# Value-bias handling in the second attention layer, its result count per pass, and the routing stage's semaphore list

A Trainium2 kernel in raw Bass, reviewed for correctness before it was run.

## The reference

~~~python
import numpy as np
import jax
import jax.numpy as jnp
def _softmax(x, axis=-1):
    return jax.nn.softmax(x, axis=axis)
def _gelu(x):
    return jax.nn.gelu(x, approximate=True)
def _silu(x):
    return jax.nn.silu(x)
def _sigmoid(x):
    return jax.nn.sigmoid(x)
def _layernorm(x, axis=-1, eps=1e-05):
    m = jnp.mean(x, axis=axis, keepdims=True)
    v = jnp.var(x, axis=axis, keepdims=True)
    return (x - m) / jnp.sqrt(v + eps)
def _scatter_add(tgt, idx, src, axis=0):
    return tgt.at[idx].add(src)
def _segment_sum(src, seg, n):
    return jax.ops.segment_sum(src, seg, n)
kernel_name = 'mk_flamingo_gated_d2_seqx_r2_78be30'
def setup_inputs(seed: int=0):
    np.random.seed(seed)
    _w = jnp.asarray
    def _rec_inputs():
        import jax
        import jax.numpy as jnp
        _rk = jax.random.key(seed)
        x = -0.0002928 + 1 * jax.random.normal(jax.random.fold_in(_rk, 1), (8, 100, 512), jnp.float32)
        _lenS = 100 - jax.random.randint(jax.random.fold_in(_rk, 7), (8,), 0, max(1, 100 // 4) + 1, jnp.int32)
        _lenS2 = 722 - jax.random.randint(jax.random.fold_in(_rk, 8), (8,), 0, max(1, 722 // 4) + 1, jnp.int32)
        _ctx_1024P = jax.random.normal(jax.random.fold_in(_rk, 11), (8, 16, 512), jnp.float32)
        _ctx_1024c = jax.random.dirichlet(jax.random.fold_in(_rk, 511), 0.3 * jnp.ones((16,), jnp.float32), (8, 722))
        _ctx_1024t = jnp.einsum('bsk,bkd->bsd', _ctx_1024c, _ctx_1024P)
        _ctx_1024t = _ctx_1024t * jax.lax.rsqrt(jnp.mean(jnp.square(_ctx_1024t)) + 1e-12) * 0.953939
        ctx_1024 = 4.13588e-05 + 0.999923 * (_ctx_1024t + 0.3 * jax.random.normal(jax.random.fold_in(_rk, 611), (8, 722, 512), jnp.float32))
        _g = jax.random.normal(jax.random.fold_in(_rk, 9001), (2, 2), jnp.float32)
        _g = jnp.sign(_g) * jnp.maximum(jnp.abs(_g), 1.0) + (_g == 0) * 1.0
        g_xattn = _g[0]
        g_ffn = _g[1]
        return (x, ctx_1024, g_xattn, g_ffn)
    x, ctx_1024, g_xattn, g_ffn = _rec_inputs()
    def _L0_xattn_setup():
        import jax, jax.numpy as jnp
        import numpy as np
        D_MODEL = 512
        NUM_HEADS = 16
        DEPTH = D_MODEL // NUM_HEADS
        B, LQ, LKV = (4, 512, 1024)
        def _xavier(key, shape):
            fan_in, fan_out = (shape[1], shape[0])
            limit = float(np.sqrt(6.0 / (fan_in + fan_out)))
            return jax.random.uniform(key, shape, jnp.float32, -limit, limit)
        def _split_heads(x, b):
            return x.reshape(b, -1, NUM_HEADS, DEPTH).transpose(0, 2, 1, 3)
        key = jax.random.key(seed)
        ks = jax.random.split(key, 6)
        return {'query': jax.random.normal(ks[0], (B, LQ, D_MODEL), jnp.float32), 'value': jax.random.normal(ks[1], (B, LKV, D_MODEL), jnp.float32), 'wq_w': _xavier(ks[2], (D_MODEL, D_MODEL)), 'wk_w': _xavier(ks[3], (D_MODEL, D_MODEL)), 'wv_w': _xavier(ks[4], (D_MODEL, D_MODEL)), 'dense_w': _xavier(ks[5], (D_MODEL, D_MODEL)), 'wq_b': jnp.zeros((D_MODEL,), jnp.float32), 'wk_b': jnp.zeros((D_MODEL,), jnp.float32), 'wv_b': jnp.zeros((D_MODEL,), jnp.float32), 'dense_b': jnp.zeros((D_MODEL,), jnp.float32)}
    _L0_xattn_all = _L0_xattn_setup()
    _L0_xattn_in = {k: v for k, v in _L0_xattn_all.items() if k in ('wq_w', 'wk_w', 'wv_w', 'dense_w', 'wq_b', 'wk_b', 'wv_b', 'dense_b')}
    del _L0_xattn_all
    def _L0_ffn_setup():
        import jax, jax.numpy as jnp
        import numpy as np
        HIDDEN = 512
        INNER = 2048
        def _weight_quant(w):
            scale = 1.0 / jnp.clip(jnp.mean(jnp.abs(w)), 1e-05)
            wq = jnp.clip(jnp.round(w * scale), -1.0, 1.0) / scale
            return w + jax.lax.stop_gradient(wq - w)
        def _act_quant(x):
            scale = 127.0 / jnp.clip(jnp.max(jnp.abs(x), axis=-1, keepdims=True), 1e-05)
            xq = jnp.clip(jnp.round(x * scale), -128.0, 127.0) / scale
            return x + jax.lax.stop_gradient(xq - x)
        def _bitlinear(x, w):
            return jnp.einsum('bsi,oi->bso', _act_quant(x), _weight_quant(w))
        key = jax.random.key(seed)
        k0, k1, k2, k3 = jax.random.split(key, 4)
        x = jax.random.normal(k0, (4, 1024, HIDDEN), dtype=jnp.float32)
        w_gate = jax.random.normal(k1, (INNER, HIDDEN), dtype=jnp.float32) / np.sqrt(HIDDEN)
        w_up = jax.random.normal(k2, (INNER, HIDDEN), dtype=jnp.float32) / np.sqrt(HIDDEN)
        w_down = jax.random.normal(k3, (HIDDEN, INNER), dtype=jnp.float32) / np.sqrt(INNER)
        return {'x': x, 'w_gate': w_gate, 'w_up': w_up, 'w_down': w_down}
    _L0_ffn_all = _L0_ffn_setup()
    _L0_ffn_in = {k: v for k, v in _L0_ffn_all.items() if k in ('w_gate', 'w_up', 'w_down')}
    del _L0_ffn_all
    def _L1_xattn_setup():
        import jax, jax.numpy as jnp
        import numpy as np
        import math
        B, S, D, H = (1, 1024, 512, 16)
        DK = D // H
        DH = 64
        LOG_T_MIN = math.log(0.1)
        LOG_T_MAX = math.log(10.0)
        def _linear(x, W, b):
            return x @ W.T + b
        key = jax.random.key(seed)
        ks = jax.random.split(key, 20)
        p = 0.02
        return {'query': jax.random.normal(ks[0], (B, S, D), jnp.float32), 'key': jax.random.normal(ks[1], (B, S, D), jnp.float32), 'value': jax.random.normal(ks[2], (B, S, D), jnp.float32), 'Wq': jax.random.normal(ks[3], (D, D), jnp.float32) * p, 'bq': jax.random.normal(ks[4], (D,), jnp.float32) * p, 'Wk': jax.random.normal(ks[5], (D, D), jnp.float32) * p, 'bk': jax.random.normal(ks[6], (D,), jnp.float32) * p, 'Wv': jax.random.normal(ks[7], (D, D), jnp.float32) * p, 'bv': jax.random.normal(ks[8], (D,), jnp.float32) * p, 'Wo': jax.random.normal(ks[9], (D, D), jnp.float32) * p, 'bo': jax.random.normal(ks[10], (D,), jnp.float32) * p, 'w1': jax.random.normal(ks[11], (DH, 3), jnp.float32) * 0.3, 'b1': jax.random.normal(ks[12], (DH,), jnp.float32) * 0.1, 'w2': jax.random.normal(ks[13], (DH, DH), jnp.float32) * 0.1, 'b2': jax.random.normal(ks[14], (DH,), jnp.float32) * 0.1, 'w3': jax.random.normal(ks[15], (1, DH), jnp.float32) * 0.1, 'b3': jnp.full((1,), (LOG_T_MIN + LOG_T_MAX) / 2, jnp.float32)}
    _L1_xattn_all = _L1_xattn_setup()
    _L1_xattn_in = {k: v for k, v in _L1_xattn_all.items() if k in ('Wq', 'bq', 'Wk', 'bk', 'Wv', 'bv', 'Wo', 'bo', 'w1', 'b1', 'w2', 'b2', 'w3', 'b3')}
    del _L1_xattn_all
    def _L1_ffn_setup():
        import jax, jax.numpy as jnp
        import numpy as np
        CAPACITY = 2
        B, S, D, E, I = (4, 2048, 512, 8, 2048)
        key = jax.random.key(seed)
        k0, k1, k2, k3, k4 = jax.random.split(key, 5)
        x = jax.random.normal(k0, (B, S, D), dtype=jnp.float32)
        gate_w = jax.random.normal(k1, (E, D), dtype=jnp.float32) * 0.006
        w_gate = jax.random.normal(k2, (E, I, D), dtype=jnp.float32) * (1.0 / np.sqrt(D))
        w_up = jax.random.normal(k3, (E, I, D), dtype=jnp.float32) * (1.0 / np.sqrt(D))
        w_down = jax.random.normal(k4, (E, D, I), dtype=jnp.float32) * (1.0 / np.sqrt(I))
        return {'x': x, 'gate_w': gate_w, 'w_gate': w_gate, 'w_up': w_up, 'w_down': w_down}
    _L1_ffn_all = _L1_ffn_setup()
    _L1_ffn_in = {k: v for k, v in _L1_ffn_all.items() if k in ('gate_w', 'w_gate', 'w_up', 'w_down')}
    del _L1_ffn_all
    return {'x': x, 'ctx_1024': ctx_1024, 'g_xattn': g_xattn, 'g_ffn': g_ffn, 'L0_xattn_wq_w': _L0_xattn_in['wq_w'], 'L0_xattn_wk_w': _L0_xattn_in['wk_w'], 'L0_xattn_wv_w': _L0_xattn_in['wv_w'], 'L0_xattn_dense_w': _L0_xattn_in['dense_w'], 'L0_xattn_wq_b': _L0_xattn_in['wq_b'], 'L0_xattn_wk_b': _L0_xattn_in['wk_b'], 'L0_xattn_wv_b': _L0_xattn_in['wv_b'], 'L0_xattn_dense_b': _L0_xattn_in['dense_b'], 'L0_ffn_w_gate': _L0_ffn_in['w_gate'], 'L0_ffn_w_up': _L0_ffn_in['w_up'], 'L0_ffn_w_down': _L0_ffn_in['w_down'], 'L1_xattn_Wq': _L1_xattn_in['Wq'], 'L1_xattn_bq': _L1_xattn_in['bq'], 'L1_xattn_Wk': _L1_xattn_in['Wk'], 'L1_xattn_bk': _L1_xattn_in['bk'], 'L1_xattn_Wv': _L1_xattn_in['Wv'], 'L1_xattn_bv': _L1_xattn_in['bv'], 'L1_xattn_Wo': _L1_xattn_in['Wo'], 'L1_xattn_bo': _L1_xattn_in['bo'], 'L1_xattn_w1': _L1_xattn_in['w1'], 'L1_xattn_b1': _L1_xattn_in['b1'], 'L1_xattn_w2': _L1_xattn_in['w2'], 'L1_xattn_b2': _L1_xattn_in['b2'], 'L1_xattn_w3': _L1_xattn_in['w3'], 'L1_xattn_b3': _L1_xattn_in['b3'], 'L1_ffn_gate_w': _L1_ffn_in['gate_w'], 'L1_ffn_w_gate': _L1_ffn_in['w_gate'], 'L1_ffn_w_up': _L1_ffn_in['w_up'], 'L1_ffn_w_down': _L1_ffn_in['w_down']}
def reference(x, ctx_1024, g_xattn, g_ffn, L0_xattn_wq_w, L0_xattn_wk_w, L0_xattn_wv_w, L0_xattn_dense_w, L0_xattn_wq_b, L0_xattn_wk_b, L0_xattn_wv_b, L0_xattn_dense_b, L0_ffn_w_gate, L0_ffn_w_up, L0_ffn_w_down, L1_xattn_Wq, L1_xattn_bq, L1_xattn_Wk, L1_xattn_bk, L1_xattn_Wv, L1_xattn_bv, L1_xattn_Wo, L1_xattn_bo, L1_xattn_w1, L1_xattn_b1, L1_xattn_w2, L1_xattn_b2, L1_xattn_w3, L1_xattn_b3, L1_ffn_gate_w, L1_ffn_w_gate, L1_ffn_w_up, L1_ffn_w_down):
    import jax
    import jax.numpy as jnp
    def _L0_xattn_ref(query, value, wq_w, wk_w, wv_w, dense_w, wq_b, wk_b, wv_b, dense_b):
        import jax, jax.numpy as jnp
        import numpy as np
        D_MODEL = 512
        NUM_HEADS = 16
        DEPTH = D_MODEL // NUM_HEADS
        B, LQ, LKV = (4, 512, 1024)
        def _xavier(key, shape):
            fan_in, fan_out = (shape[1], shape[0])
            limit = float(np.sqrt(6.0 / (fan_in + fan_out)))
            return jax.random.uniform(key, shape, jnp.float32, -limit, limit)
        def _split_heads(x, b):
            return x.reshape(b, -1, NUM_HEADS, DEPTH).transpose(0, 2, 1, 3)
        b = query.shape[0]
        q = query @ wq_w.T + wq_b
        k = value @ wk_w.T + wk_b
        v = value @ wv_w.T + wv_b
        q = _split_heads(q, b)
        k = _split_heads(k, b)
        v = _split_heads(v, b)
        scale = jnp.sqrt(jnp.asarray(DEPTH, q.dtype))
        scores = jnp.einsum('bhqd,bhkd->bhqk', q, k) / scale
        attn = jax.nn.softmax(scores, axis=-1)
        ctx = jnp.einsum('bhqk,bhkd->bhqd', attn, v)
        ctx = ctx.transpose(0, 2, 1, 3).reshape(b, -1, D_MODEL)
        return ctx @ dense_w.T + dense_b
    def _L0_ffn_ref(x, w_gate, w_up, w_down):
        import jax, jax.numpy as jnp
        import numpy as np
        HIDDEN = 512
        INNER = 2048
        def _weight_quant(w):
            scale = 1.0 / jnp.clip(jnp.mean(jnp.abs(w)), 1e-05)
            wq = jnp.clip(jnp.round(w * scale), -1.0, 1.0) / scale
            return w + jax.lax.stop_gradient(wq - w)
        def _act_quant(x):
            scale = 127.0 / jnp.clip(jnp.max(jnp.abs(x), axis=-1, keepdims=True), 1e-05)
            xq = jnp.clip(jnp.round(x * scale), -128.0, 127.0) / scale
            return x + jax.lax.stop_gradient(xq - x)
        def _bitlinear(x, w):
            return jnp.einsum('bsi,oi->bso', _act_quant(x), _weight_quant(w))
        gate = jax.nn.silu(_bitlinear(x, w_gate))
        up = _bitlinear(x, w_up)
        return _bitlinear(gate * up, w_down)
    def _L1_xattn_ref(query, key, value, Wq, bq, Wk, bk, Wv, bv, Wo, bo, w1, b1, w2, b2, w3, b3):
        import jax, jax.numpy as jnp
        import numpy as np
        import math
        B, S, D, H = (1, 1024, 512, 16)
        DK = D // H
        DH = 64
        LOG_T_MIN = math.log(0.1)
        LOG_T_MAX = math.log(10.0)
        def _linear(x, W, b):
            return x @ W.T + b
        b, sq, d = query.shape
        sk = key.shape[1]
        h, dk = (H, DK)
        Q = _linear(query, Wq, bq).reshape(b, sq, h, dk).transpose(0, 2, 1, 3)
        K = _linear(key, Wk, bk).reshape(b, sk, h, dk).transpose(0, 2, 1, 3)
        V = _linear(value, Wv, bv).reshape(b, sk, h, dk).transpose(0, 2, 1, 3)
        qk = jnp.einsum('bhqd,bhkd->bhqk', Q, K)
        scores = qk / math.sqrt(dk)
        mean_sim = scores.mean(axis=(-2, -1))
        max_sim = scores.max(axis=-1).mean(axis=-1)
        probs = jax.nn.softmax(scores, axis=-1)
        entropy_proxy = jnp.var(probs, axis=-1, ddof=1).mean(axis=-1)
        feats = jnp.stack([mean_sim, max_sim, entropy_proxy], axis=-1)
        hidden = jax.nn.gelu(_linear(feats, w1, b1), approximate=False)
        hidden = jax.nn.gelu(_linear(hidden, w2, b2), approximate=False)
        log_t = jnp.clip(_linear(hidden, w3, b3), LOG_T_MIN, LOG_T_MAX)
        t = jnp.exp(log_t)[..., None]
        attn_scores = qk / (2.0 * t)
        attn = jax.nn.softmax(attn_scores, axis=-1)
        attn = jnp.nan_to_num(attn, nan=0.0)
        out = jnp.einsum('bhqk,bhkd->bhqd', attn, V)
        out = out.transpose(0, 2, 1, 3).reshape(b, sq, d)
        return _linear(out, Wo, bo)
    def _L1_ffn_ref(x, gate_w, w_gate, w_up, w_down):
        import jax, jax.numpy as jnp
        import numpy as np
        CAPACITY = 2
        B, S, D = x.shape
        E = gate_w.shape[0]
        k = S // E * CAPACITY
        logits = jnp.einsum('bsd,ed->bse', x, gate_w)
        affinity = jax.nn.softmax(logits, axis=-1)
        affinity = jnp.transpose(affinity, (0, 2, 1))
        gating, idx = jax.lax.top_k(affinity, k)
        bidx = jnp.arange(B)[:, None, None]
        x_in = x[bidx, idx]
        h = jax.nn.silu(jnp.einsum('bekd,eid->beki', x_in, w_gate)) * jnp.einsum('bekd,eid->beki', x_in, w_up)
        x_e = jnp.einsum('beki,edi->bekd', h, w_down)
        out = jnp.zeros_like(x).at[bidx, idx].add(gating[..., None] * x_e)
        return out
    x = x + jnp.tanh(g_xattn[0]) * _L0_xattn_ref(_layernorm(x, axis=-1), ctx_1024, L0_xattn_wq_w, L0_xattn_wk_w, L0_xattn_wv_w, L0_xattn_dense_w, L0_xattn_wq_b, L0_xattn_wk_b, L0_xattn_wv_b, L0_xattn_dense_b)
    x = x + jnp.tanh(g_ffn[0]) * _L0_ffn_ref(_layernorm(x, axis=-1), L0_ffn_w_gate, L0_ffn_w_up, L0_ffn_w_down)
    x = x + jnp.tanh(g_xattn[1]) * _L1_xattn_ref(_layernorm(x, axis=-1), ctx_1024, ctx_1024, L1_xattn_Wq, L1_xattn_bq, L1_xattn_Wk, L1_xattn_bk, L1_xattn_Wv, L1_xattn_bv, L1_xattn_Wo, L1_xattn_bo, L1_xattn_w1, L1_xattn_b1, L1_xattn_w2, L1_xattn_b2, L1_xattn_w3, L1_xattn_b3)
    x = x + jnp.tanh(g_ffn[1]) * _L1_ffn_ref(_layernorm(x, axis=-1), L1_ffn_gate_w, L1_ffn_w_gate, L1_ffn_w_up, L1_ffn_w_down)
    return x
_drawn_inputs = setup_inputs
def setup_inputs(seed=0):
    import zlib
    import numpy as np
    out = dict(_drawn_inputs(seed))
    spreads = {'g_ffn': (-1.0, 0.6),
     'L0_xattn_wq_b': (0.0, 0.404),
     'L0_xattn_wk_b': (0.0, 2.0),
     'L0_xattn_wv_b': (0.0, 0.1),
     'L0_xattn_dense_b': (0.0, 0.1)}
    factors = {'L1_xattn_bq': 8.0,
     'L1_xattn_bk': 64.0,
     'L1_xattn_bv': 7.042,
     'L1_xattn_bo': 3.14,
     'L1_xattn_w1': 8.0,
     'L1_xattn_b1': 52.069,
     'L1_xattn_w2': 8.0,
     'L1_xattn_b2': 200.0,
     'L1_xattn_w3': 8.0}
    for name, (base, spread) in spreads.items():
        noise = np.random.default_rng([zlib.crc32(name.encode()), seed]).standard_normal(out[name].shape)
        drawn = base * np.exp(spread * noise) if base else spread * noise
        out[name] = jnp.asarray(drawn.astype(out[name].dtype))
    for name, factor in factors.items():
        out[name] = (out[name] * factor).astype(out[name].dtype)
    return out
~~~

## The kernel before

This version passed the check below.

Parts that the change does not touch are left out, as marked.

~~~python
from contextlib import ExitStack
import concourse.bass as bass
from concourse import mybir
F32 = mybir.dt.float32
F32R = mybir.dt.float32r
BF16 = mybir.dt.bfloat16
ALU = mybir.AluOpType
ACT = mybir.ActivationFunctionType
AX = mybir.AxisListType.X
P = 128
NB, NQ, D = 8, 100, 512
NK = 722
NH, DH = 16, 32
DC = D // P
HPC = P // DH
KC = (NK + P - 1) // P
KFULL = NK // P
KREST = NK - KFULL * P
KHALF = NK // 2
KEVEN = KHALF + KHALF % 2
NKPAD = KHALF + KEVEN
BANK = 512
INNER = 2048
NE = 8
CAP = NQ // NE * 2
SLOTS = NB * CAP
LN_EPS = 1e-5
ROUND = 12582912.0
QMAX = 127.0
LOG_T_MIN, LOG_T_MAX = -2.302585092994046, 2.302585092994046
FREE = 1
def ksize(j):
    return P if j < KFULL else KREST
SPLIT = ((0, 0), (0, 1), (1, 0))
# ... lines 35 to 40 left out
class Mem:
# ... lines 42 to 48 left out
    def sb(self, name, shape, dt=F32):
        return self.ctx.enter_context(self.nc.sbuf_tensor(f"{self.tag}_{name}", shape, dt))
    def ps(self, name, shape, dt=F32):
        return self.ctx.enter_context(self.nc.psum_tensor(f"{self.tag}_{name}", shape, dt))
    def sem(self, name):
        self.sems.append(self.nc.alloc_semaphore(f"{self.tag}_{name}"))
        return self.sems[-1]
class Chain:
    def __init__(self, eng, sem):
        self.eng, self.sem, self.n, self.base = eng, sem, 0, 0
    def __call__(self, ins):
        ins.then_inc(self.sem, 1)
        self.n += 1
        self.eng.wait_ge(self.sem, self.base + self.n)
    def loop(self, i, per):
        self.base, self.n = self.before + i * per, 0
    def enter(self):
        self.before, self.n, self.base = self.n, 0, 0
    def leave(self, passes, per):
        if self.n != per:
            raise ValueError(f"{self.n} results in a pass, {per} were said")
# ... lines 70 to 98 left out
def attention_stage(nc, S, layer, ctx_dram, wq, bq, wk, bk, wv, bv, wo, bo, mlp=None, following=()):
    L1 = mlp is not None
    tag = f"at{layer}"
    with ExitStack() as ctx:
# ... lines 103 to 113 left out
        QT = sb("QT", [P, DC, NQ])
        q_dram = nc.dram_tensor(f"{tag}_queries", (NB, P, DC * NQ), F32, kind="Internal").ap()
        Qm = sb("Qm", [P, 2, DC, HPC, NQ], F32R)
        KT = sb("KT", [P, 2, DC, NKPAD], F32R)
        V = sb("V", [P, KC, D])
        group = sb("group", [P, HPC])
        head_rows = sb("head_rows", [NH, D])
        QB = NB // 2
        LAG = 3
        NP = NH if L1 else LAG + 2
        n_w, n_q = 3 * DC * D, DC * QB * NQ
        w_nat = [S.place(n) for n in range(3)]
        q_room = S.room[:, n_w:n_w + n_q]
        xnT = S.room[:, n_w + n_q:n_w + 3 * n_q].rearrange("p (c n) -> p c n", c=DC)
        at = 0 if L1 else n_w + n_q
        probs = S.room[:, at:at + NP * NK].rearrange("p (h k) -> p h k", h=NP)
        probsT = sb("probsT", [P, 2, KC, NQ])
        neg_max, denom, rdenom = (sb(n, [P, NH]) for n in ("neg_max", "denom", "rdenom"))
        rdenT, OT = sb("rdenT", [NH, NQ]), sb("OT", [P, DC, NQ])
        ksum = sb("ksum", [P, DC, 2])
        wqT = V[:, 0:DC, :]
        if L1:
            w1, b1, w2, b2, w3, b3 = mlp
            DM = w1.shape[0]
            scores = probs
            junk = [probsT[0:NQ].rearrange("p a j q -> p (a j q)")[:, 0:NK], xn[0:NQ].rearrange("p a d -> p (a d)")[:, 0:NK]]
            maxs, denom1, sqsum, varr = (sb(n, [P, NH]) for n in ("maxs", "denom1", "sqsum", "varr"))
            qsum, ksum1, qk4 = sb("qsum", [P, NB, DC]), sb("ksum1", [P, DC]), sb("qk4", [P, DC])
            qk_heads = sb("qk_heads", [P, DC, HPC])
            w1_all = probsT[:, 0].rearrange("p j q -> p (j q)")[:, 0:3 * DM].rearrange("p (o j) -> p o j", j=3)
            w1_scaled = sb("w1_scaled", [P, 3, DM])
            w2_nat, w2T = sb("w2_nat", [DM, DM]), sb("w2T", [DM, P])
            w3_col, w3_all = sb("w3_col", [DM, 1]), sb("w3_all", [DM, P])
            b1_col, b2_col, b3_all = sb("b1_col", [DM, 1]), sb("b2_col", [DM, 1]), sb("b3_all", [P, 1])
            hid1, hid2 = sb("hid1", [DM, NH]), sb("hid2", [DM, NH])
            log_t, inv_t, ratio, bias2 = (sb(n, [P, NH]) for n in ("log_t", "inv_t", "ratio", "bias2"))
        Q_half = [q_room.rearrange("p (b c q) -> p b c q", b=QB, c=DC), xnT[:, :, 0:QB * NQ].rearrange("p c (b q) -> p b c q", b=QB)]
        wide = ps("wide", [P, 4, BANK])
        tb = ps("tb", [P, 2, BANK])
        ob = ps("ob", [P, BANK])
        mb = ps("mb", [P, BANK])
        w_in = list(S.loads)
        wo_in = w_in[0] + 16
        S.loads[0] += 16
        whigh_ready, wT_ready, wT_copied, wT_mm = (sem(n) for n in ("whigh_ready", "wT_ready", "wT_copied", "wT_mm"))
        small_in, ctx_in, dve_own = (sem(n) for n in ("small_in", "ctx_in", "dve_own"))
        var_ready, std_ready, pre_done = (sem(n) for n in ("var_ready", "std_ready", "pre_done"))
        xn_ready, xnT_mm, xnT_ready, q_mm, q_out = (sem(n) for n in ("xn_ready", "xnT_mm", "xnT_ready", "q_mm", "q_out"))
        front_mm, high_done, front_out = (sem(n) for n in ("front_mm", "high_done", "front_out"))
        q_stored, q_in, pads_done, bias_added = (sem(n) for n in ("q_stored", "q_in", "pads_done", "bias_added"))
# ... lines 164 to 167 left out
        pT_mm0, pT_mm1, pT_act, pT_dve = (sem(n) for n in ("pT_mm0", "pT_mm1", "pT_act", "pT_dve"))
        pv_mm, ot_ready, y_mm, x_done, group_own, rows_own = (sem(n) for n in ("pv_mm", "ot_ready", "y_mm", "x_done", "group_own", "rows_own"))
        if L1:
            first_exp, square_act, square_dve, score_out, stat_ready, h1_mm, h1_act, h2_mm, h2_act, t_mm, clip_ready, inv_ready, ratio_ready = (
# ... lines 172 to 174 left out
        S_FREE = score_out if L1 else exp_done
        NSMALL = 4 + (6 if L1 else 0)
        NF = KC + 2 * DC
        QG = 2 * DC
        sizes = [ksize(j) for j in range(KC)]
        HALVES = (3, KC - 3)
        scale = float(DH) ** -0.5
        K_PARTS = [(g, i) for g in range(KC, NF) for i in range(DC)]
        if L1:
            FRONT = {-4: [(g, DC - 1) for g in range(4)], -3: [(g, DC - 1) for g in range(4, KC)], -1: K_PARTS[0:8]}
# ... lines 185 to 187 left out
        else:
            FRONT = {k: [(3 * k + n, DC - 1) for n in range(3)] for k in range(2)}
            FRONT[2], FRONT[3], FRONT[4] = K_PARTS[0:4], K_PARTS[4:10], K_PARTS[10:]
        V_AFTER = {4: (0,), 8: (1,), 12: (2,), NH: (3, 4)}
        def front_units(step):
            return [g for g, i in FRONT.get(step, ()) if i == DC - 1]
        with nc.Block() as block:
            @block.sync
            def _(sp):
# ... lines 197 to 203 left out
                if L1:
                    sp.dma_start(w1_all[:], w1.rearrange("(a o) j -> a o j", a=1).broadcast_to([P, DM, 3])).then_inc(small_in, 16)
                    sp.dma_start(w2_nat[:], w2).then_inc(small_in, 16)
                    sp.dma_start(w3_col[:], w3.rearrange("a d -> d a"), allow_slow_non_contiguous=True).then_inc(small_in, 16)
# ... lines 208 to 232 left out
            def _(pe):
# ... lines 234 to 299 left out
                def batch(b, final):
# ... lines 301 to 378 left out
                    else:
# ... lines 380 to 395 left out
                        for h in range(NH + 1):
# ... lines 397 to 404 left out
                            next_front(h)
                    pe.wait_ge(ot_ready, b + 1)
                    for c in range(DC):
                        last = nc.tensor.matmul(ob[0:NQ, :], OT[:, c, :], woT[:, c, :], start=(c == 0), stop=(c == DC - 1))
# ... lines 409 to 414 left out
                pe.wait_ge(rows_own, 3)
                pe.wait_ge(pre_done, 2 if L1 else 1)
                with pe.Fori(0, NB - 1) as b:
                    batch(b, False)
                batch(NB - 1, True)
            @block.scalar
            def _(act):
# ... lines 422 to 453 left out
                def batch(b, final):
# ... lines 455 to 461 left out
                    def probsT_out(h):
                        act.wait_ge(pT_mm0, b * NH + h + 1)
                        nc.scalar.activation(probsT[:, h % 2, 0:HALVES[0], :], tb[:, 0, 0:HALVES[0] * NQ].rearrange("p (j q) -> p j q", j=HALVES[0]),
                                             ACT.Relu if L1 else ACT.Copy).then_inc(pT_act, 1)
                    if not L1:
                        values_out(0)
# ... lines 468 to 481 left out
                    else:
# ... lines 483 to 504 left out
                        AHEAD = 2
# ... lines 506 to 519 left out
            def _(pool):
# ... lines 521 to 539 left out
                pool.wait_ge(pre_done, 1)
                nc.gpsimd.tensor_tensor(S.X[0:NQ], S.X[0:NQ], bias_o[0:NQ, :].unsqueeze(1).broadcast_to([NQ, NB, D]), ALU.add).then_inc(bias_added, 1)
            @block.vector
            def _(dve):
# ... lines 544 to 551 left out
                link(last)
                nc.vector.tensor_scalar(std[0:NQ, :], mean_var[0:NQ, :, 1], LN_EPS, None, ALU.add).then_inc(var_ready, 1)
                dve.wait_ge(std_ready, 1)
                link(nc.vector.reciprocal(rstd[0:NQ, :], std[0:NQ, :]))
# ... lines 556 to 568 left out
                for g in range(QG):
                    half, o = g // DC, g % DC
                    dve.wait_ge(q_mm, g + 1)
                    nc.vector.tensor_scalar(Q_half[half][:, :, o, :], wide[:, g % 4, 0:QB * NQ].rearrange("p (b q) -> p b q", b=QB),
                                            scale, bias_q[:, o:o + 1], ALU.mult, ALU.add).then_inc(q_out, 1)
                    if g == DC:
                        last = nc.vector.tensor_scalar(bias_o[:], bias_o[:], S.tanh_g[:, layer:layer + 1], None, ALU.mult)
# ... lines 576 to 586 left out
                def front(b, g):
# ... lines 588 to 593 left out
                    else:
                        o, half = (g - KC) // 2, (g - KC) % 2
                        k = slice(half * KHALF, (half + 1) * KHALF)
                        nc.vector.scalar_tensor_tensor(out=KT[:, 1, o, k], in0=bank[:, 0:KHALF], scalar=bias_k[:, o:o + 1],
                                                       in1=KT[:, 0, o, k].bitcast(F32), op0=ALU.add, op1=ALU.subtract).then_inc(front_out, 1)
                        r = g - KC - 1
                        if 0 <= r < HPC:
# ... lines 601 to 606 left out
                            if r == HPC - 1:
                                last.then_inc(qm_ready, 1)
                def batch(b, final):
                    def next_front(step):
                        if not final:
                            for g in front_units(step):
                                front(b + 1, g)
                    def values_out(j):
                        dve.wait_ge(v_mm, b * KC + j + 1)
                        nc.vector.tensor_copy(V[0:sizes[j], j, :], tb[0:sizes[j], j % 2, :]).then_inc(v_dve, 1)
                    def probsT_out(h):
                        dve.wait_ge(pT_mm1, FREE + b * NH + h + 1)
                        nc.vector.tensor_scalar(probsT[:, h % 2, HALVES[0]:KC, :], tb[:, 1, 0:HALVES[1] * NQ].rearrange("p (j q) -> p j q", j=HALVES[1]),
                                                0.0, None, ALU.max).then_inc(pT_dve, 1)
                    def invert_denom():
                        dve.wait_ge(exp_done, b * NH + NH)
                        link(nc.vector.reciprocal(rdenom[0:NQ, :], denom[0:NQ, :]))
                        nc.vector.tensor_scalar(rdenom[0:NQ, :], rdenom[0:NQ, :], 0.0, None, ALU.max).then_inc(rd_ready, 1)
                    def rdenT_out():
                        dve.wait_ge(rdT_mm, b + 1)
                        nc.vector.tensor_copy(rdenT[:], mb[0:NH, 0:NQ]).then_inc(rdT_ready, 1)
                    def spread_out():
                        dve.wait_ge(rdR_mm, b + 1)
                        link(nc.vector.tensor_copy(OT[:], mb[:, 0:DC * NQ].rearrange("p (c q) -> p c q", c=DC)))
                    if not L1:
                        for h in range(NH + LAG + 1):
                            if h == NH + 3:
                                spread_out()
                            if h == 2:
                                for j in range(1, KC, 2):
                                    values_out(j)
                            if h < NH:
                                dve.wait_ge(score_mm, b * NH + h + 1)
                                nc.vector.tensor_reduce(neg_max[0:NQ, h:h + 1].unsqueeze(2), wide[0:NQ, 2 * (h % 2):2 * (h % 2) + 2, 0:KHALF],
                                                        axis=mybir.AxisListType.XY, op=ALU.max, negate=True).then_inc(max_ready, 1)
                            if LAG <= h < NH + LAG:
                                probsT_out(h - LAG)
                            if h == NH:
                                invert_denom()
                            if h == NH + 1:
                                rdenT_out()
                            if h < NH + 3:
                                next_front(h - NH)
                    else:
                        def square(h):
                            dve.wait_ge(first_exp, b * NH + h + 1)
                            nc.vector.tensor_tensor_reduce(junk[0], junk[0], junk[0], 1.0, 0.0, ALU.mult, ALU.add,
                                                           sqsum[0:NQ, h:h + 1]).then_inc(square_dve, 1)
                        for h in range(NH + 1):
                            if h < NH:
                                dve.wait_ge(score_mm, b * NH + h + 1)
                                nc.vector.tensor_scalar(scores[0:NQ, h, :].rearrange("p (s k) -> p s k", s=2),
                                                        wide[0:NQ, 2 * (h % 2):2 * (h % 2) + 2, 0:KHALF], 0.0, -3.0e38,
                                                        ALU.add, ALU.max, accum_out=maxs[0:NQ, h:h + 1]).then_inc(score_out, 1)
                            if h >= 1:
                                dve.wait_ge(score_out, b * NH + h)
# ... lines 663 to 665 left out
                            if h == 3:
                                link(nc.vector.tensor_reduce(ksum1[:], ksum[:], axis=AX, op=ALU.add))
                                link(nc.vector.tensor_tensor(qk4[:].unsqueeze(1), one(qsum[:], b), ksum1[:].unsqueeze(1), ALU.mult))
                                link(nc.vector.tensor_tensor(qk_heads[:], qk4[:].unsqueeze(2).broadcast_to([P, DC, HPC]),
                                                             group[:].unsqueeze(1).broadcast_to([P, DC, HPC]), ALU.mult))
                            for j in V_AFTER.get(h, ()):
                                if j % 2 == 1:
                                    values_out(j)
                        dve.wait_ge(square_act, FREE + (b + 1) * (NH // 2))
                        dve.wait_ge(square_dve, FREE + (b + 1) * (NH // 2))
                        link(nc.vector.reciprocal(denom1[0:NQ, :], denom1[0:NQ, :]))
                        link(nc.vector.tensor_tensor(sqsum[0:NQ, :], sqsum[0:NQ, :], denom1[0:NQ, :], ALU.mult))
                        link(nc.vector.tensor_tensor(sqsum[0:NQ, :], sqsum[0:NQ, :], denom1[0:NQ, :], ALU.mult))
                        nc.vector.tensor_scalar(varr[0:NQ, :], sqsum[0:NQ, :], -1.0 / NK, 1.0 / (NK - 1), ALU.add, ALU.mult).then_inc(stat_ready, 1)
                        next_front(-4)
                        values_out(KC - 1)
                        next_front(-3)
                        dve.wait_ge(t_mm, b + 1)
                        link(nc.vector.tensor_scalar(log_t[0:NQ, :], mb[0:NQ, 0:NH], b3_all[0:NQ, :], LOG_T_MIN, ALU.add, ALU.max))
                        nc.vector.tensor_scalar(log_t[0:NQ, :], log_t[0:NQ, :], LOG_T_MAX, None, ALU.min).then_inc(clip_ready, 1)
                        dve.wait_ge(inv_ready, b + 1)
                        link(nc.vector.tensor_scalar(ratio[0:NQ, :], inv_t[0:NQ, :], 0.5 * float(DH) ** 0.5, None, ALU.mult))
                        nc.vector.tensor_tensor(bias2[0:NQ, :], neg_max[0:NQ, :], ratio[0:NQ, :], ALU.mult).then_inc(ratio_ready, 1)
                        for h in range(NH):
                            if h == NH - 2:
                                invert_denom()
                            probsT_out(h)
                            if h == NH - 1:
                                rdenT_out()
                            next_front(h - 1)
                        spread_out()
                    dve.wait_ge(pv_mm, FREE + b + 1)
                    link(nc.vector.tensor_tensor(OT[:], ob[:, 0:DC * NQ].rearrange("p (c q) -> p c q", c=DC), OT[:], ALU.mult))
                    nc.vector.tensor_tensor(OT[:], OT[:], bias_v[:].unsqueeze(2).broadcast_to([P, DC, NQ]), ALU.add).then_inc(ot_ready, 1)
                    if L1:
                        next_front(NH - 1)
                        next_front(NH)
                    else:
                        next_front(3)
                    dve.wait_ge(y_mm, b + 1)
                    dve.wait_ge(bias_added, 1)
                    xb = one(S.X[0:NQ], b)
                    nc.vector.scalar_tensor_tensor(out=xb, in0=ob[0:NQ, :].unsqueeze(1), scalar=S.tanh_g[0:NQ, layer:layer + 1], in1=xb,
                                                   op0=ALU.mult, op1=ALU.add).then_inc(x_done, 1)
                    if not L1:
                        next_front(4)
                dve.wait_ge(group_own, 3)
                for g in range(NF):
                    front(0, g)
                if L1:
                    dve.wait_ge(q_out, QG)
                    for half in range(2):
                        last = nc.vector.tensor_reduce(qsum[:, half * QB:(half + 1) * QB], Q_half[half], axis=AX, op=ALU.add)
                    link(last)
                link.enter()
                per = 3 + (3 + 3 + 2 if L1 else 0)
                with dve.Fori(0, NB - 1) as b:
                    link.loop(b, per)
                    batch(b, False)
                link.leave(NB - 1, per)
                batch(NB - 1, True)
class State:
    def load_room(self, sp, sources):
        for n, src in enumerate(sources):
            sp.dma_start(self.place(n), src).then_inc(self.room_in[n], 16)
            self.loads[n] += 16
    def place(self, n):
        return self.room[:, n * DC * D:(n + 1) * DC * D].rearrange("p (o i) -> p o i", o=DC)
def square(w):
    return w.rearrange("(o p) i -> p o i", p=P)
def start_state(nc, ctx):
    S = State()
    m = Mem(nc, ctx, "all")
    S.X = m.sb("x", [P, NB, D])
    S.ident = m.sb("ident", [P, P])
    S.identb = m.sb("identb", [P, P], BF16)
    S.ones = m.sb("ones", [P, P])
    S.room = m.sb("room", [P, NH * NK])
    S.room_in = [m.sem(f"room_in{n}") for n in range(3)]
    S.loads = [0, 0, 0]
    S.tanh_g = m.sb("tanh_g", [P, 4])
    return S
def quantised_stage(nc, S, w_gate, w_up, w_down, following):
    with ExitStack() as ctx:
        m = Mem(nc, ctx, "ffn0")
        sb, ps, sem = m.sb, m.ps, m.sem
        RB = INNER // P
        PIECE = 4 * D
# ... lines 754 to 783 left out
        NT = RB * D // (2 * BANK)
        NPC = INNER // BANK
# ... lines 786 to 789 left out
        with nc.Block() as block:
# ... lines 791 to 905 left out
            def _(dve):
# ... lines 907 to 918 left out
                link(last)
                nc.vector.tensor_scalar(std[0:NQ, :], mean_var[0:NQ, :, 1], LN_EPS, None, ALU.add).then_inc(var_ready, 1)
                def steps(src, top, step, recip):
                    link(nc.vector.tensor_reduce(top, src, axis=AX, op=ALU.max, apply_absolute_value=True))
                    link(nc.vector.tensor_scalar(step, top, 1e-5, 1.0 / QMAX, ALU.max, ALU.mult))
                    link(nc.vector.reciprocal(recip, step))
                def quantise_rows(b):
# ... lines 926 to 930 left out
                    link(nc.vector.tensor_scalar(xn[0:NQ, :], xn[0:NQ, :], -QMAX - 1.0, ROUND, ALU.max, ALU.add))
                    nc.vector.tensor_scalar(xq[0:NQ, :], xn[0:NQ, :], -ROUND, None, ALU.add).then_inc(xq_ready, 1)
                    nc.vector.tensor_scalar(gu_step[0:NQ, :], w_step[0:NQ, 0:2], x_step[0:NQ, :], None, ALU.mult).then_inc(step_ready, 1)
                def hidden_part(b, n):
# ... lines 935 to 938 left out
                def batch(b, left):
# ... lines 940 to 945 left out
                    if left >= 1:
                        hidden_part(b + 1, 1)
                    nc.vector.tensor_scalar(hq[0:NQ, :], hz[0:NQ, :], -ROUND, None, ALU.add).then_inc(hq_ready, 1)
                    link(nc.vector.tensor_scalar(y_step[0:NQ, :], h_step[0:NQ, :], w_step[0:NQ, 2:3], S.tanh_g[0:NQ, 2:3], ALU.mult, ALU.mult))
                    if left >= 1:
# ... lines 951 to 957 left out
                    nc.vector.scalar_tensor_tensor(out=xb, in0=ob[0:NQ, :].unsqueeze(1), scalar=y_step[0:NQ, :], in1=xb,
                                                   op0=ALU.mult, op1=ALU.add).then_inc(x_done, 1)
                for n in range(3):
                    dve.wait_ge(abs_done, 4 * (n + 1))
                    nc.vector.tensor_reduce(abs_sum[:, n:n + 1], abs_part[:, n, :], axis=AX, op=ALU.add).then_inc(part_sum, 1)
                    dve.wait_ge(sum_mm, n + 1)
                    link(nc.vector.tensor_scalar(w_step[:, n:n + 1], mb[:, n:n + 1], 1.0 / (INNER * D), 1e-5, ALU.mult, ALU.max))
                    link(nc.vector.reciprocal(w_scale[:, n:n + 1], w_step[:, n:n + 1]))
                    for k in range(4):
# ... lines 967 to 969 left out
                        if n >= 2 and k == 0:
                            dve.wait_ge(wT_mm, NT * (n - 1))
                        nc.vector.tensor_scalar(tern[:, n % 2, k * PIECE:(k + 1) * PIECE], r, -ROUND, None, ALU.add).then_inc(tern_ready, 1)
                        dve.wait_ge(tern_ready, 4 * n + k + 1)
                    if n == 0:
# ... lines 975 to 991 left out
def mixture_stages(nc, S, gate_w, w_gate, w_up, w_down, out):
    with ExitStack() as ctx:
# ... lines 994 to 996 left out
        W = ExpertWeights(m, S, w_gate, w_up, w_down)
# ... lines 998 to 1001 left out
HALF = NE // 2 * CAP // 2
IB = INNER // P
LOAD = 4
NL = 3 * IB // LOAD
NSLOT = 6
# ... lines 1007 to 1021 left out
def routing_stage(nc, S, gate_w, xinT, scatter, W):
    PAIRS = NB * NE
    with ExitStack() as ctx:
        m = Mem(nc, ctx, "route")
        sb, ps, sem = m.sb, m.ps, m.sem
        gw, gwT = sb("gw", [NE, D]), sb("gwT", [P, DC, NE])
        stats, mean_var = sb("stats", [P, NB, 6]), sb("mean_var", [P, NB, 2])
        std, rstd = sb("std", [P, NB]), sb("rstd", [P, NB])
        xs = sb("xs", [P, 2, D])
        xT = sb("xT", [P, 2, DC, NQ])
        logits = sb("logits", [P, NB, NE])
        top, total = sb("top", [P, NB]), sb("total", [P, NB])
        aff = sb("aff", [P, PAIRS])
        affT, work = sb("affT", [PAIRS, NQ]), sb("work", [PAIRS, NQ])
        best = sb("best", [PAIRS, 3, 8])
        maskT = sb("maskT", [PAIRS, NQ])
        mask, rank = sb("mask", [P, PAIRS]), sb("rank", [P, PAIRS])
        upto = sb("upto", [P, NQ])
        slot = sb("slot", [P, CAP])
        onehot = sb("onehot", [P, NB, NE * CAP])
        gated = sb("gated", [P, NB, NE * CAP])
        hot_b, gated_b = sb("hot_b", [P, 2, NE * CAP]), sb("gated_b", [P, 2, NE * CAP])
        tb = ps("tb", [P, 2, BANK])
        lb, rb, gb0 = (ps(n, [P, BANK]) for n in ("lb", "rb", "gb"))
        gb = [gb0, rb]
        xb_ps = [ps("xb_ps", [P, 2, BANK]), tb]
        (gw_in, gwT_mm, gwT_ready, xs_ready, xT_mm, xT_ready, logit_mm, logit_out, sub_done, exp_done, aff_ready, affT_mm,
         mask_ready, mask_mm, mask_out, rank_mm, hot_ready, batch_ready, gather_mm, gather_dve, gather_act, gatedT_mm, gatedT_out, dve_own,
         pool_own, var_ready, std_ready) = (sem(n) for n in (
             "gw_in", "gwT_mm", "gwT_ready", "xs_ready", "xT_mm", "xT_ready", "logit_mm", "logit_out", "sub_done", "exp_done",
             "aff_ready", "affT_mm", "mask_ready", "mask_mm", "mask_out", "rank_mm", "hot_ready", "batch_ready", "gather_mm",
             "gather_dve", "gather_act", "gatedT_mm", "gatedT_out", "dve_own", "pool_own", "var_ready", "std_ready"))
        with nc.Block() as block:
            @block.sync
            def _(sp):
                sp.dma_start(gw[:], gate_w).then_inc(gw_in, 16)
                for n in range(NSLOT):
                    W.load(sp, 0, n)
            @block.gpsimd
            def _(pool):
                nc.gpsimd.memset(upto[:], 1.0).then_inc(pool_own, 1)
                pool.wait_ge(pool_own, 1)
                nc.gpsimd.affine_select(out=upto[:], in_=upto[:], compare_op=ALU.is_ge, fill=0.0, base=0,
                                        pattern=[[1, NQ]], channel_multiplier=-1).then_inc(pool_own, 1)
                nc.gpsimd.iota(slot[:], [[1, CAP]], base=1, channel_multiplier=0,
                               allow_small_or_imprecise_dtypes=True).then_inc(pool_own, 1)
            @block.tensor
            def _(pe):
                pe.sem_inc(gatedT_mm, 2 * FREE)
                pe.wait_ge(gw_in, 16)
                for c in range(DC):
                    last = nc.tensor.transpose(rb[:, c * NE:(c + 1) * NE], gw[:, c * P:(c + 1) * P], S.ident[0:NE, 0:NE])
                last.then_inc(gwT_mm, 1)
                pe.wait_ge(gwT_ready, 1)
                with pe.Fori(0, NB // 2) as b2:
# ... lines 1077 to 1086 left out
                    last.then_inc(logit_mm, 1)
                pe.wait_ge(aff_ready, 1)
                nc.tensor.transpose(rb[0:PAIRS, 0:NQ], aff[0:NQ, :], S.ident[0:NQ, 0:NQ]).then_inc(affT_mm, 1)
                pe.wait_ge(mask_ready, 1)
                nc.tensor.transpose(lb[0:NQ, 0:PAIRS], maskT[:], S.ident[0:PAIRS, 0:PAIRS]).then_inc(mask_mm, 1)
                pe.wait_ge(mask_out, 1)
                pe.wait_ge(pool_own, 3)
                nc.tensor.matmul(rb[0:NQ, 0:PAIRS], upto[0:NQ, :], mask[0:NQ, :], start=True, stop=True).then_inc(rank_mm, 1)
                with pe.Fori(0, NB // 2) as b2:
                    for r in range(2):
                        b = b2 * 2 + r
                        pe.wait_ge(batch_ready, b + 1)
                        pe.wait_ge(gather_dve, b + 1)
                        pe.wait_ge(gather_act, b + 1)
                        for c in range(DC):
                            last = nc.tensor.matmul(xb_ps[r][:, c // 2, (c % 2) * NE * CAP:(c % 2 + 1) * NE * CAP], xs[0:NQ, r, c * P:(c + 1) * P],
                                                    hot_b[0:NQ, r, :], start=True, stop=True)
                        last.then_inc(gather_mm, 1)
                        pe.wait_ge(gatedT_out, b + 1)
                        for h in range(2):
                            last = nc.tensor.transpose(gb[r][0:2 * HALF, h * NQ:(h + 1) * NQ],
                                                       gated_b[0:NQ, r, h * 2 * HALF:(h + 1) * 2 * HALF], S.ident[0:NQ, 0:NQ])
                        last.then_inc(gatedT_mm, 1)
            def gather_half(copy, b, r, half):
                for c in (2 * half, 2 * half + 1):
# ... lines 1112 to 1115 left out
            def _(act):
# ... lines 1117 to 1126 left out
                with act.Fori(0, NB // 2) as b2:
                    for r in range(2):
                        b = b2 * 2 + r
                        act.wait_ge(gather_mm, b + 1)
                        gather_half(nc.scalar.copy, b, r, 1).then_inc(gather_act, 1)
                        act.wait_ge(gatedT_mm, 2 * FREE + b + 1)
                        nc.scalar.copy(one(scatter[:], b), gb[r][0:2 * HALF, 0:2 * NQ].rearrange("p (a h q) -> p a h q", a=1, h=2)).then_inc(gatedT_out, 1)
            @block.vector
            def _(dve):
# ... lines 1136 to 1145 left out
                link(last)
                nc.vector.tensor_scalar(std[0:NQ, :], mean_var[0:NQ, :, 1], LN_EPS, None, ALU.add).then_inc(var_ready, 1)
                dve.wait_ge(std_ready, 1)
                link(nc.vector.reciprocal(rstd[0:NQ, :], std[0:NQ, :]))
# ... lines 1150 to 1165 left out
                nc.vector.tensor_tensor(aff[0:NQ, :].rearrange("p (b e) -> p b e", b=NB), logits[0:NQ],
                                        total[0:NQ, :].unsqueeze(2).broadcast_to([NQ, NB, NE]), ALU.mult).then_inc(aff_ready, 1)
                dve.wait_ge(affT_mm, 1)
                nc.vector.tensor_copy(affT[:], rb[0:PAIRS, 0:NQ])
                link(nc.vector.tensor_copy(work[:], rb[0:PAIRS, 0:NQ]))
                for k in range(CAP // 8):
                    link(nc.vector.max(best[:, k, :], work[:]))
                    link(nc.vector.match_replace(work[:], best[:, k, :], work[:], -1.0))
                nc.vector.tensor_scalar(maskT[:], work[:], 0.0, None, ALU.is_lt).then_inc(mask_ready, 1)
                dve.wait_ge(mask_mm, 1)
                nc.vector.tensor_copy(mask[0:NQ, :], lb[0:NQ, 0:PAIRS]).then_inc(mask_out, 1)
                dve.wait_ge(rank_mm, 1)
                dve.wait_ge(mask_out, 1)
                link(nc.vector.tensor_tensor(rank[0:NQ, :], rb[0:NQ, 0:PAIRS], mask[0:NQ, :], ALU.mult))
                hot = onehot[0:NQ].rearrange("p b (e s) -> p (b e) s", e=NE)
# ... lines 1181 to 1184 left out
                with dve.Fori(0, NB // 2) as b2:
                    for r in range(2):
                        b = b2 * 2 + r
                        dve.wait_ge(gatedT_mm, b + 1)
                        normalise(b, r)
                        nc.vector.tensor_copy(hot_b[0:NQ, r, :].unsqueeze(1), one(onehot[0:NQ], b))
                        nc.vector.tensor_copy(gated_b[0:NQ, r, :].unsqueeze(1), one(gated[0:NQ], b)).then_inc(batch_ready, 1)
                    for r in range(2):
                        b = b2 * 2 + r
                        dve.wait_ge(gather_mm, b + 1)
                        gather_half(nc.vector.tensor_copy, b, r, 0).then_inc(gather_dve, 1)
def experts_stage(nc, S, W, xinT, yT):
    NGU = 2 * IB
    NGRP = NGU + DC * IB // 4
    AHEAD = 2
    NT, NHB, NW = 3, 3, 4
    with ExitStack() as ctx:
# ... lines 1202 to 1221 left out
        with nc.Block() as block:
# ... lines 1223 to 1324 left out
            def _(dve):
# ... lines 1326 to 1342 left out
                def expert(e, final):
                    for g in range(NGRP + 2):
                        if 7 <= g <= NGU + 1 and g % 2 == 1:
                            hidden_rest(e, (g - 7) // 2)
                        if 2 <= g <= NGU + 1:
                            k, u = g - 2, (g - 2) // 2
                            dve.wait_ge(part_out, e * NGU + k + 1)
                            nc.vector.tensor_tensor((gate_sum, up_sum)[k % 2][:, u % 2, :], hb[:, k % NHB, 0:SLOTS], part[:, k % NHB, :],
                                                    ALU.add).then_inc(sum_out, 1)
                        if 4 <= g <= NGU and g % 2 == 0:
                            hidden(e, (g - 4) // 2)
                        if g > NGU + 1 and (g - NGU) % 4 == 1:
                            d = (g - NGU) // 4 - 1
                            dve.wait_ge(y_part, e * DC + d + 1)
                            nc.vector.tensor_tensor(yT[:, d, :, bass.ds(e, 1), :], yb[:, d % 2, 0:SLOTS].rearrange("p (b a s) -> p b a s", b=NB, a=1),
                                                    y_rest[:].rearrange("p (b a s) -> p b a s", b=NB, a=1), ALU.add).then_inc(y_out, 1)
                        if g < NGRP and not (final and g + AHEAD >= NGRP):
                            rest(e, g + AHEAD)
# ... lines 1361 to 1373 left out
def combine_stage(nc, S, scatter, yT, out):
    with ExitStack() as ctx:
        m = Mem(nc, ctx, "comb")
        sb, ps, sem = m.sb, m.ps, m.sem
        K = 2 * HALF
# ... lines 1379 to 1386 left out
        with nc.Block() as block:
            @block.vector
            def _(dve):
                dve.sem_inc(res_ready, 2 * FREE)
                with dve.Fori(0, NB // 2) as b2:
                    for r in range(2):
                        b = b2 * 2 + r
                        nc.vector.tensor_copy(y_b[:, r].rearrange("p c (a n) -> p c a n", a=1),
                                              yT[:, :, bass.ds(b, 1)].rearrange("p c a e s -> p c a (e s)"))
                        nc.vector.tensor_copy(scat_b[:, r].unsqueeze(1), one(scatter[:], b)).then_inc(batch_ready, 1)
                    for r in range(2):
                        dve.wait_ge(yT_mm, b2 * 4 + 2 * r + 2)
                        nc.vector.tensor_copy(y_nat[:, r, 1, :], tb[0:K, r, 1, :]).then_inc(y_dve, 1)
                    for r in range(2):
# ... lines 1401 to 1403 left out
                        nc.vector.scalar_tensor_tensor(out=res[0:NQ, r, :].unsqueeze(1), in0=ob[0:NQ, r, :].unsqueeze(1), scalar=S.tanh_g[0:NQ, 3:4],
                                                       in1=one(S.X[0:NQ], b), op0=ALU.mult, op1=ALU.add).then_inc(res_ready, 1)
            @block.scalar
            def _(act):
# ... lines 1408 to 1419 left out
            def _(pe):
                with pe.Fori(0, NB // 2) as b2:
                    for r in range(2):
                        b = b2 * 2 + r
                        pe.wait_ge(batch_ready, b + 1)
                        for h in range(2):
                            for c in range(DC):
# ... lines 1427 to 1435 left out
def flamingo(nc, x, ctx_1024, g_xattn, g_ffn, a0, f0, a1, mlp, f1, out):
    with ExitStack() as ctx:
        S = start_state(nc, ctx)
# ... lines 1439 to 1447 left out
_MLP = ["L1_xattn_" + n for n in ("w1", "b1", "w2", "b2", "w3", "b3")]
_F1 = ["L1_ffn_" + n for n in ("gate_w", "w_gate", "w_up", "w_down")]
def kernel(**inputs):
# ... lines 1451 to 1456 left out
    for name in ["x", "ctx_1024", "g_xattn", "g_ffn"] + _A0 + _F0 + _A1 + _MLP + _F1:
        a = _np.ascontiguousarray(inputs[name])
        arrays[f"in_{name}_dram"] = a
        args[name] = nc.dram_tensor(f"in_{name}_dram", a.shape, _mybir.dt.from_np(a.dtype), kind="ExternalInput").ap()
    out = nc.dram_tensor("out_0_dram", (NB, NQ, D), F32, kind="ExternalOutput").ap()
# ... lines 1462 to 1465 left out
~~~

## The change

The reference zeroes attention weights that come out NaN, so a query row without a valid softmax must contribute zero, value bias included. The kernel adds the value bias after normalisation, so in the L1 layer the change keeps the bias only where the spread reciprocal denominator is positive. It builds that masked bias once per batch in a new tile `v_bias` and adds it in place of the broadcast `bias_v`. It also drops the semaphore `hot_ready` from the routing stage.

~~~diff
--- before.py
+++ after.py
@@ -135,8 +135,9 @@
         if L1:
             w1, b1, w2, b2, w3, b3 = mlp
             DM = w1.shape[0]
             scores = probs
+            v_bias = sb("v_bias", [P, DC, NQ])
             junk = [probsT[0:NQ].rearrange("p a j q -> p (a j q)")[:, 0:NK], xn[0:NQ].rearrange("p a d -> p (a d)")[:, 0:NK]]
             maxs, denom1, sqsum, varr = (sb(n, [P, NH]) for n in ("maxs", "denom1", "sqsum", "varr"))
             qsum, ksum1, qk4 = sb("qsum", [P, NB, DC]), sb("ksum1", [P, DC]), sb("qk4", [P, DC])
             qk_heads = sb("qk_heads", [P, DC, HPC])
@@ -627,8 +628,11 @@
                         nc.vector.tensor_copy(rdenT[:], mb[0:NH, 0:NQ]).then_inc(rdT_ready, 1)
                     def spread_out():
                         dve.wait_ge(rdR_mm, b + 1)
                         link(nc.vector.tensor_copy(OT[:], mb[:, 0:DC * NQ].rearrange("p (c q) -> p c q", c=DC)))
+                        if L1:
+                            link(nc.vector.scalar_tensor_tensor(out=v_bias[:], in0=OT[:], scalar=0.0, in1=bias_v[:].unsqueeze(2).broadcast_to([P, DC, NQ]),
+                                                                op0=ALU.is_gt, op1=ALU.mult))
                     if not L1:
                         for h in range(NH + LAG + 1):
                             if h == NH + 3:
                                 spread_out()
@@ -695,9 +699,9 @@
                             next_front(h - 1)
                         spread_out()
                     dve.wait_ge(pv_mm, FREE + b + 1)
                     link(nc.vector.tensor_tensor(OT[:], ob[:, 0:DC * NQ].rearrange("p (c q) -> p c q", c=DC), OT[:], ALU.mult))
-                    nc.vector.tensor_tensor(OT[:], OT[:], bias_v[:].unsqueeze(2).broadcast_to([P, DC, NQ]), ALU.add).then_inc(ot_ready, 1)
+                    nc.vector.tensor_tensor(OT[:], OT[:], v_bias[:] if L1 else bias_v[:].unsqueeze(2).broadcast_to([P, DC, NQ]), ALU.add).then_inc(ot_ready, 1)
                     if L1:
                         next_front(NH - 1)
                         next_front(NH)
                     else:
@@ -717,9 +721,9 @@
                     for half in range(2):
                         last = nc.vector.tensor_reduce(qsum[:, half * QB:(half + 1) * QB], Q_half[half], axis=AX, op=ALU.add)
                     link(last)
                 link.enter()
-                per = 3 + (3 + 3 + 2 if L1 else 0)
+                per = 3 + (3 + 3 + 2 + 1 if L1 else 0)
                 with dve.Fori(0, NB - 1) as b:
                     link.loop(b, per)
                     batch(b, False)
                 link.leave(NB - 1, per)
@@ -1045,12 +1049,12 @@
         lb, rb, gb0 = (ps(n, [P, BANK]) for n in ("lb", "rb", "gb"))
         gb = [gb0, rb]
         xb_ps = [ps("xb_ps", [P, 2, BANK]), tb]
         (gw_in, gwT_mm, gwT_ready, xs_ready, xT_mm, xT_ready, logit_mm, logit_out, sub_done, exp_done, aff_ready, affT_mm,
-         mask_ready, mask_mm, mask_out, rank_mm, hot_ready, batch_ready, gather_mm, gather_dve, gather_act, gatedT_mm, gatedT_out, dve_own,
+         mask_ready, mask_mm, mask_out, rank_mm, batch_ready, gather_mm, gather_dve, gather_act, gatedT_mm, gatedT_out, dve_own,
          pool_own, var_ready, std_ready) = (sem(n) for n in (
              "gw_in", "gwT_mm", "gwT_ready", "xs_ready", "xT_mm", "xT_ready", "logit_mm", "logit_out", "sub_done", "exp_done",
-             "aff_ready", "affT_mm", "mask_ready", "mask_mm", "mask_out", "rank_mm", "hot_ready", "batch_ready", "gather_mm",
+             "aff_ready", "affT_mm", "mask_ready", "mask_mm", "mask_out", "rank_mm", "batch_ready", "gather_mm",
              "gather_dve", "gather_act", "gatedT_mm", "gatedT_out", "dve_own", "pool_own", "var_ready", "std_ready"))
         with nc.Block() as block:
             @block.sync
             def _(sp):
~~~

## The check

The check is the build for the chip, then a run in the instruction-level simulator with its race detector on. The run must end, and the outputs must be finite and agree with the reference within bounds. The ways it can end:

A. it passes
B. a data race: two accesses to the same memory (SBUF, PSUM or DRAM) that nothing orders, a PSUM bank conflict among them
C. a semaphore race: a wait that different increments can meet, or an increment or clear that is not ordered with a wait and can change what the wait sees
D. deadlock or hang: instructions wait on each other for ever, whether the build finds the cycle, the simulator stops, or the run times out
E. NaN or inf turns up in an output or on the way
F. wrong values: finite, but they differ from the reference by more than the check allows
G. a read of memory that was never written or still holds another tile's data, or an access out of bounds
H. the build refuses the kernel: no space, an operand or instruction that the hardware rules do not allow, or a check of the builder such as low-precision accumulation
I. the chip stops the program with an error

## The review, before the run

**Count of linked results, L1.** `leave` raises if a pass does not make exactly `per` results.
- The three common links are the reciprocal in `invert_denom`, the copy in `spread_out` and the `OT` multiply.
- The L1 links are `ksum1`, `qk4` and `qk_heads` (3), `denom1` and the two `sqsum` products (3), and `log_t` and `ratio` (2). That is 11, the old value.
- The new `link(...scalar_tensor_tensor...)` makes 12, and `3 + (3 + 3 + 2 + 1 if L1 else 0)` gives 12.
- L0 does not take the new branch and stays at 3.
- `link.loop(b, per)` therefore steps its base by the right amount on each of the 7 looped passes, and the final pass continues from there.
- No visible line of another engine waits on the chain's semaphore. `qk_heads` reaches its reader through the later `stat_ready`, and `OT` through `ot_ready`.

**Order of `OT` and `v_bias`.**
- The copy of `mb` into `OT` is linked, so it has completed before the mask instruction reads `OT`.
- The mask instruction is linked too, so `v_bias` is complete before `OT` is overwritten by the product with `ob` and before the final add reads it.
- Across batches, the add that reads `v_bias` increments `ot_ready`. PE waits `ot_ready, b + 1` before the output matmul, and DVE waits `y_mm, b + 1` before its next batch. The next write of `v_bias` is therefore ordered after the old read, also for a race detector.
- `v_bias` is written in full, [P, DC, NQ], before any read, so there is no uninitialised read.

**`mb` and `ob`.** Only the first instruction of `spread_out` reads `mb`, and it does so under `rdR_mm`. The new instruction is SBUF to SBUF and touches no PSUM bank. The wait on `pv_mm` still precedes the `ob` read. The extra wait is on DVE's own instruction, so it closes no cycle between engines.

**`bias_v` read earlier in the batch.** DVE now reads it before the `pv_mm` wait. It already uses `bias_q` from the small loads in the query phase, and `bias_k` in `front(0, g)` before the first batch. The small loads share `small_in`. The wait itself is in omitted lines, but it must precede these earlier uses.

**Operand rules.**
- In0, in1 and out are all fp32 [128, 4, 100] and start at partition 0, so the quadrant hazard between two SBUF inputs does not arise.
- The zero-step broadcast of `bias_v` is the one the old add used.
- `scalar=0.0` is an immediate, where the visible uses of this instruction pass a pointer scalar. The Trainium skill's vector page, "VectorE: DVE Perf Modes", allows either kind of scalar operand.

**Numerics.**
- For finite rows the largest exponent is about 0, so `denom` lies roughly between 1 and 722 and `rdenom` is at least about 0.0014.
- The spread puts these positive values in `OT`, `is_gt` gives 1.0, and `v_bias` equals `bias_v` exactly. The sum is unchanged.
- For a NaN row, `max(…, 0.0)` and the L1 Relu/max on `probsT` are meant to leave zeros. The bias would now vanish too, as the reference wants.

**`hot_ready`.** Both tuples lose the same name at the same position: 26 targets and 26 strings remain. No visible line uses it; PE waits on `batch_ready`. A use in omitted lines would raise a NameError when the kernel is built.

**SBUF space, the least trusted place.**
- `v_bias` costs 4·100·4 = 1600 bytes per partition.
- Persistent state is about 63.9 KB (`room` 46,208, `x` 16,384).
- The visible L1 tiles add about 62 KB: `KT` 23,136, `Qm` 12,800, `V` 12,288, `probsT` 4,800 and smaller ones.
- The omitted tiles (transposed weights, context and its transpose in high and low parts, `xn`, `bias_o`) can plausibly add 75 to 83 KB.
- The total is then 202 to 210 KB, against about 213,000 bytes usable by the skill's SBUF page. It probably fits, but the aliasing of `w1_all`, `junk` and `wqT` and the queries kept in DRAM show that space was scarce.

Chances: A 87%, B 2%, C 1%, D 1%, E 1%, F 1%, G 1%, H 6%, I 0%.

Forecast: A.

## The result

The version passed the check.

## Which parts matter

Each of these was run through the same check:

- the change without its part at lines 631 to 631 (from `if not L1:`) of the kernel before: was refused by the build ("ValueError: 11 results in a pass, 12 were said /   line 1444, in flamingo: attention_stage(nc, S, 1, ctx_1024, *a1, mlp=mlp) /   line 543, in attention_stage: @block.vector")
- the change without its part at lines 699 to 699 (from `nc.vector.tensor_tensor(OT[:], OT[:], bias_v[:].unsqueeze(2).broadcast`) of the kernel before: passed the check

## Why

The new instruction and the new count belong together, and a run shows it. With the mask instruction left out and `per = 3 + (3 + 3 + 2 + 1 if L1 else 0)` kept, the build refused with "ValueError: 11 results in a pass, 12 were said". `leave` compares the `link` calls of the looped pass with the number given. The pass has three common results and eight L1 results, and `link(nc.vector.scalar_tensor_tensor(out=v_bias[:], ...` makes the twelfth. By the same code, adding the instruction and leaving `per` at 11 would be refused too (not run). L0 skips the branch and keeps 3.

That refusal came while the kernel was being built, so it says nothing about values. A version with the count also set back to 11 would read `v_bias` without any write to it. That is not run.

Inside a batch, each linked step on DVE waits for its own result:
- The copy from `mb` into `OT` is linked, so the mask instruction reads finished values.
- The mask instruction is linked, so `v_bias` is complete, and `OT` has been read, before the product with `ob` overwrites `OT`.
- That product is linked as well, and the final add follows it.

Across batches, the add raises `ot_ready`. PE waits with `pe.wait_ge(ot_ready, b + 1)` before the output matmul, and DVE waits with `dve.wait_ge(y_mm, b + 1)` before its next batch; the line that raises `y_mm` is left out, and is taken to belong to that matmul. The next write of `v_bias` therefore comes after the last read. Dropping `link` from the mask instruction and taking 1 off the count would remove the direct wait between it and the overwrite of `OT`; what the race detector would say is not run.

The numbers hold because a positive `OT` gives 1.0 from `is_gt`, and `mult` by `bias_v` then returns `bias_v`. With finite scores the row's largest exponent is about zero, so the denominator is finite and its reciprocal positive. The second run fits this: with the final add back at the broadcast `bias_v`, the check still passed. On the checked inputs, masked and plain bias are alike within the bounds, so the masking is not needed for this pass.

That run does not prove that the mask is one at every element; it shows only that any difference stays inside the bounds. Nothing shown feeds a row whose softmax is NaN. Whether `rdenom` and `probsT` become zero for such a row, and the bias with them, is not run.

The tile of 1600 bytes per partition fits, since the build accepted it. How much room is left is not shown.

Taking `hot_ready` out of both tuples at the same position keeps 26 names against 26 semaphores. Removing it from only one would make the unpacking fail, and removing different names would shift the names against their tags (neither run). The build passed, so no line that it executes uses the name.

## On a chip

The Trainium skill ("VectorE: DVE Perf Modes") reports that a VectorE read right after a VectorE write can be stale on silicon without a semaphore between them; the `link` around the copy into `OT` supplies that wait before the mask instruction reads it, by the code. Nothing shown tells how the chip's `ALU.max` and `ALU.is_gt` treat NaN, which is the case the mask exists for, so that stays open.

## The review in hindsight

The forecast was right. The deciding step was the count: "That is 11, the old value", then 12 with the new link against a `per` of 12. The run without the mask instruction confirmed both figures, with 11 results made and 12 declared.

The numeric step also held up. "`v_bias` equals `bias_v` exactly. The sum is unchanged" predicts that the final add may use either operand, and the run with the old add passed. That run supports equality within the check's bounds, which is weaker than the word "exactly"; the argument for exactness rests on the code.

The review gave its least trust to SBUF space, with an estimated range of 202 to 210 KB. The build's acceptance closes that doubt, though the estimate itself remains unconfirmed. For a NaN row the review wrote that the maxima "are meant to leave zeros", which leaves the point open, as the runs do; its next sentence, that the bias "would now vanish too", depends on that point.

## What to carry to other kernels

Where a loop's semaphore base is computed from a declared number of results per pass, recount the results whenever an instruction is added or removed, for each branch separately; here a mismatch of one was refused by the build. When a change guards against a case that the inputs may never hold, a pass shows that the ordinary path stays within the check's bounds on those inputs, and may leave the guard itself untested. On VectorE, a result that the next VectorE instruction reads needs a wait or an explicit drain, so check both sides of an inserted step.
